# A change to a kernel

A Trainium2 kernel in raw Bass. Each change is traced through the code before it is run; then its result is given, and at the end why.

## The inputs

The reference program's inputs, by name, type and shape:

~~~text
x: float32 [2, 256, 256]
ctx_1024: float32 [2, 4096, 256]
mask_BxS2_bk0: bool [2, 4096]
mask_BxS2_ik0: int32 [2, 4096]
L0_xattn_Wq: float32 [256, 256]
L0_xattn_bq: float32 [256]
L0_xattn_Wk: float32 [256, 256]
L0_xattn_bk: float32 [256]
L0_xattn_Wv: float32 [256, 256]
L0_xattn_bv: float32 [256]
L0_xattn_Wo: float32 [256, 256]
L0_xattn_bo: float32 [256]
L0_attn_scale1: float32 [256]
L0_attn_scale2: float32 [256]
L0_attn_gamma: float32 [256]
L0_attn_qkv_w: float32 [768, 256]
L0_attn_proj_w: float32 [256, 256]
L0_attn_proj_b: float32 [256]
L0_attn_conv1_w: float32 [512, 256]
L0_attn_conv1_b: float32 [512]
L0_attn_conv2_w: float32 [256, 512]
L0_attn_conv2_b: float32 [256]
L0_ffn_w1_w: float32 [1024, 256]
L0_ffn_w1_s: float32 [1024]
L0_ffn_w2_w: float32 [1024, 256]
L0_ffn_w2_s: float32 [1024]
L0_ffn_h1_w: float32 [1024, 1024]
L0_ffn_h1_s: float32 [1024]
L0_ffn_h2_w: float32 [1024, 1024]
L0_ffn_h2_s: float32 [1024]
L0_ffn_w3_w: float32 [256, 1024]
L0_ffn_w3_s: float32 [256]
L1_xattn_Wq: float32 [256, 256]
L1_xattn_bq: float32 [256]
L1_xattn_Wk: float32 [256, 256]
L1_xattn_bk: float32 [256]
L1_xattn_Wv: float32 [256, 256]
L1_xattn_bv: float32 [256]
L1_attn_Wq: float32 [256, 256]
L1_attn_Wk: float32 [256, 256]
L1_attn_Wv: float32 [256, 256]
L1_attn_gamma: float32 [1]
L1_ffn_gate_w: float32 [8, 256]
L1_ffn_w_gate: float32 [8, 128, 256]
L1_ffn_w_up: float32 [8, 128, 256]
L1_ffn_w_down: float32 [8, 256, 128]
L2_xattn_Wq: float32 [256, 256]
L2_xattn_bq: float32 [256]
L2_xattn_Wk: float32 [256, 256]
L2_xattn_bk: float32 [256]
L2_xattn_Wv: float32 [256, 256]
L2_xattn_bv: float32 [256]
L2_attn_W_k: float32 [256, 256]
L2_attn_W_v: float32 [256, 256]
L2_attn_W_o: float32 [256, 256]
L2_ffn_router_w: float32 [256, 8]
L2_ffn_router_b: float32 [8]
L2_ffn_routed_w1: float32 [8, 256, 128]
L2_ffn_routed_w3: float32 [8, 256, 128]
L2_ffn_routed_w2: float32 [8, 128, 256]
L2_ffn_shared_w1: float32 [2, 256, 128]
L2_ffn_shared_w3: float32 [2, 256, 128]
L2_ffn_shared_w2: float32 [2, 128, 256]
L3_xattn_q_w: float32 [256, 256]
L3_xattn_q_b: float32 [256]
L3_xattn_k_w: float32 [256, 256]
L3_xattn_k_b: float32 [256]
L3_xattn_v_w: float32 [256, 256]
L3_xattn_v_b: float32 [256]
L3_attn_Wq: float32 [256, 256]
L3_attn_Wk: float32 [256, 256]
L3_attn_Wv: float32 [512, 256]
L3_attn_Wg: float32 [512, 256]
L3_attn_Wo: float32 [256, 512]
L3_attn_gnorm_w: float32 [128]
L3_ffn_wq: float32 [256, 256]
L3_ffn_bq: float32 [256]
L3_ffn_wk: float32 [256, 256]
L3_ffn_bk: float32 [256]
L3_ffn_wv: float32 [256, 256]
L3_ffn_bv: float32 [256]
L3_ffn_wo: float32 [256, 256]
L3_ffn_bo: float32 [256]
L3_ffn_ln1_g: float32 [256]
L3_ffn_ln1_b: float32 [256]
L3_ffn_ln2_g: float32 [256]
L3_ffn_ln2_b: float32 [256]
L3_ffn_wr: float32 [256, 8]
L3_ffn_w1: float32 [8, 256, 1024]
L3_ffn_b1: float32 [8, 1024]
L3_ffn_w2: float32 [8, 1024, 256]
L3_ffn_b2: float32 [8, 256]
~~~

## The kernel

This version passes the check below. Parts that the changes do not touch are left out, as marked.

~~~python
import itertools
from contextlib import ExitStack
import numpy as np
import concourse.bass as bass
from concourse import mybir
ALU = mybir.AluOpType
ACT = mybir.ActivationFunctionType
F32 = mybir.dt.float32
BF16 = mybir.dt.bfloat16
U8 = mybir.dt.uint8
I32 = mybir.dt.int32
AX = mybir.AxisListType.X
# ... lines 13 to 43 left out
        for name, cols in entries:
# ... lines 45 to 48 left out
WHERE, SPAN, TOTAL = places()
class Silent:
    def then_inc(self, *a):
        return self
# ... lines 53 to 61 left out
    def inc(self, what, *point, by=1):
        what = f"{self.name}_{what}"
        self.count[what] = self.count.get(what, 0) + by
        assert self.at.get(point, (what,))[0] == what, point
        self.latest = self.at[point] = (what, self.count[what])
        return self.semaphore(what), by
# ... lines 68 to 71 left out
    def wait_ge(self, *points):
        need = {}
        for p in points:
            if p is None:
                continue
            what, value = self.at.get(p, (None, 0))
            assert what or type(self.e) is Silent, p
            if value > max(self.seen.get(what, 0), need.get(what, 0)):
                need[what] = value
        for what, value in need.items():
            self.seen[what] = value
            self.e.wait_ge(self.semaphore(what), value)
    def wait_last(self):
        what, value = self.latest
# ... lines 86 to 88 left out
class Banks:
    def __init__(self, has):
        self.has, self.busy, self.rings = has, {}, []
    def ring(self, *slots):
        self.rings.append(Ring(self, slots))
        return self.rings[-1]
# ... lines 95 to 98 left out
    def of(self, *use):
        return self.has.get(use, (0, 1))
class Ring:
    def __init__(self, banks, slots):
        self.banks, self.slots, self.i = banks, slots, 0
    def take(self, use, *gone):
        slot = self.slots[self.i % len(self.slots)]
        self.i += 1
        before = [p for b in slot for p in self.banks.busy.get(b, ())]
        for b in slot:
            self.banks.busy[b] = gone
        assert self.banks.has.setdefault(use, slot) == slot, use
        return slot[0], before
def mm(te, o, pairs, first=True, final=True):
    n = len(pairs)
    for k, (l, r) in enumerate(pairs):
        last = te.matmul(o, l, r, start=first and k == 0, stop=final and k == n - 1, skip_group_check=True)
    return last
def mat(a, kt):
    return a.rearrange("p (k o) -> p k o", k=kt)
def tok(i):
    return slice(i * 128, i * 128 + 128)
def up8(a):
    return a.unsqueeze(2).to_broadcast([128, 4, 8])
def perceiver(nc, pack, x_in, ctx_n, ctx_t, mask0, mask1, rows9, out):
    with ExitStack() as ctx:
        def sb(name, shape, dt=F32):
            return ctx.enter_context(nc.sbuf_tensor(name, shape, dt))
        PS = ctx.enter_context(nc.psum_tensor("PS", [128, 8, 512], F32))
# ... lines 128 to 134 left out
        AR = sb("AR", [128, 15640])
# ... lines 136 to 143 left out
        def view(base, off, *shape):
            n = int(np.prod(shape))
            a = base[:, off:off + n]
            if len(shape) == 2:
                a = a.rearrange("p (a b) -> p a b", b=shape[1])
            if len(shape) == 3:
                a = a.rearrange("p (a b c) -> p a b c", b=shape[1], c=shape[2])
            if len(shape) == 4:
                a = a.rearrange("p (a b c d) -> p a b c d", b=shape[1], c=shape[2], d=shape[3])
            return a
# ... lines 154 to 156 left out
        def sm(*shape):
            n = int(np.prod(shape))
            a = view(SM, sm_at[0], *shape)
            sm_at[0] += n
            assert sm_at[0] < 1150
            return a
        def placed(stage, base, off, first=None, end=None):
# ... lines 164 to 168 left out
            got = {}
# ... lines 170 to 178 left out
        banks = Banks(has)
        PB = banks.ring((0,), (1,), (2,), (3,), (4,), (5,))
        def bank(*use):
            return PS[:, banks.of(*use)[0], :]
# ... lines 183 to 211 left out
        def norm_act(ac, s, rs, name="h"):
# ... lines 213 to 242 left out
        def turn_out(pr, s, name, dst, which):
            for i in range(which, 4, 2):
                pr.wait_ge((name + "_ps", s, i))
                copy = pr.e.copy if which else pr.e.tensor_copy
# ... lines 247 to 293 left out
        def job_half_pe(pe, ring, kind, n, half):
            cols, pairs, first, final = job_halves(kind, n)[half]
# ... lines 296 to 307 left out
        def job_act(ac, kind, n):
            ps = bank("job", kind, n)
# ... lines 310 to 366 left out
        def begin_act(ac, s, rs, name="h"):
# ... lines 368 to 405 left out
        def xattn(s, W, scale, places, masked):
            sm_begin()
            rs_n, st, mv = sm(4), sm(4, 6), sm(4, 2)
            Wq, Wk, Wv = (mat(W[k], 2) for k in ("Wq", "Wk", "Wv"))
            S = [view(AR, places[k], KEYS) for k in range(2)]
            PT = [view(AR, places[2] + 512 * k, 512) for k in range(4)]
            QT = view(AR, places[2], 2, 512)
            OT, CX = HT, Hf.rearrange("p (k t) -> p k t", k=2)
# ... lines 414 to 418 left out
            def pe_part(pe):
# ... lines 420 to 460 left out
                src, Wf, ready = OT, Wv, [("ot", s, i) for i in range(4)]
                if project:
# ... lines 463 to 467 left out
                    src, Wf, ready = CX, mat(W["Wo"], 2), [("cx", s, m) for m in range(2)]
# ... lines 469 to 508 left out
                        ve.tensor_reduce(mxc[:, i, c:c + 1], o, AX, ALU.max).then_inc(*dv.inc("score", "mxc", s, i, c))
# ... lines 510 to 683 left out
        def dve_1(dv):
# ... lines 685 to 698 left out
            for b2, m in bm:
                ps = bank("km", 1, b2, m)
# ... lines 701 to 708 left out
            for b2, m in bm:
                ps, t = bank("at", 1, b2, m), tmp1[:, b2, m * 256:m * 256 + 256]
# ... lines 711 to 722 left out
                ve.tensor_tensor(y, y, HB1[:, i, :], ALU.add).then_inc(*dv.inc("proj", "yh", 1, i))
# ... lines 724 to 783 left out
        for name, cols in PACK["s2"]:
# ... lines 785 to 835 left out
        def act_2(ac):
# ... lines 837 to 846 left out
            for l in range(2):
                for m in range(8):
                    ac.wait_ge(("l_ps", 2, l, m), *[(f"h{l}", 2, k) for k in range(8)])
                    ae.activation(dst[:, m, :], bank("l", 2, l, m), ACT.Gelu,
                                  scale=W2["h1s" if l == 0 else "h2s"][:, m:m + 1]).then_inc(
# ... lines 852 to 894 left out
        def pe_4(pe):
# ... lines 896 to 910 left out
            for i in range(4):
                b, before = PB.take(("s", 4, i), ("p", 4, i))
                pe.wait_ge(*before, *[(n, 4, m) for n, m in fg4])
                mm(te, PS[:, b, 0:256], [(GT4[:, m, tok(i)], FT4[:, m, (i // 2) * 256:(i // 2) * 256 + 256])
                                         for m in range(2)]).then_inc(*pe.inc("score", "s_ps", 4, i))
# ... lines 916 to 922 left out
        def evict_4(pr, which):
            copy = pr.e.copy if which else pr.e.tensor_copy
            for n, m in fg4[which::2]:
                pr.wait_ge((n + "_ps", 4, m))
                copy((FT4 if n == "f" else GT4)[:, m, :], bank(n, 4, m)).then_inc(*pr.inc("proj", n, 4, m))
            for i in range(which, 4, 2):
                pr.wait_ge(("v_ps", 4, i))
                copy(HV4[:, i, :], bank("v", 4, i)[:, 0:256]).then_inc(*pr.inc("proj", "v", 4, i))
        def turned_4(pr, which):
            copy = pr.e.copy if which else pr.e.tensor_copy
            for i in range(which, 4, 2):
                pr.wait_ge(("pt_ps", 4, i))
                copy(PT4[:, i, :], bank("pt", 4, i)[:, 0:256]).then_inc(*pr.inc("turn", "pt", 4, i))
# ... lines 936 to 959 left out
        def act_4(ac):
# ... lines 961 to 965 left out
            for i in range(4):
                ac.wait_ge(("nb", 4, i))
                ac.e.activation(P4[:, i, :], bank("s", 4, i)[:, 0:256], ACT.Exp, bias=nb4[:, i:i + 1],
                                accum_out=sum4[:, i:i + 1]).then_inc(*ac.inc("exp", "p", 4, i))
# ... lines 970 to 1001 left out
        def logits_dve(dv, s, lg, row=None):
# ... lines 1003 to 1009 left out
        def rows8_pe(pe, s, R):
            b, before = PB.take(("rt", s), ("rt", s))
            pe.wait_ge(*before, ("R", s))
# ... lines 1013 to 1015 left out
        def rows8_dve(dv, s, dst):
            dv.wait_ge(("rt_ps", s))
            dv.e.tensor_copy(dst, PS[0:8, banks.of("rt", s)[0], :]).then_inc(*dv.inc("route", "rt", s))
        ACC = [PS[:, 6 + i // 2, (i % 2) * 256:(i % 2) * 256 + 256] for i in range(4)]
        def experts(s, W, n, n_gated, R, RT, work, gate_first):
# ... lines 1021 to 1025 left out
            ready = lambda e: ("h", s, "gated" if gate_first else "row" if e < n_gated else "up", e)
            def pe_part(pe):
# ... lines 1028 to 1038 left out
                def down(e):
                    pe.wait_ge(ready(e))
                    h = HB[e % 3]
                    for i in range(4):
                        z = te.matmul(ACC[i], h[:, tok(i)], W[f"d{e}"], start=e == 0 and i % 2 == 0, stop=e == n - 1,
                                      skip_group_check=True)
# ... lines 1045 to 1047 left out
                rows8_pe(pe, s, R)
                for e in range(n):
                    if e < n_gated:
                        b, before = PB.take(("rb", s, e), ("rb", s, e))
                        pe.wait_ge(*before, ("rt", s))
                        te.matmul(PS[:, b, :], W["esel"][0:8, e * 128:e * 128 + 128], RT, start=True, stop=True,
                                  skip_group_check=True).then_inc(*pe.inc("expert", "rb_ps", s, e))
# ... lines 1055 to 1084 left out
            def act_part(ac):
                ae = ac.e
                for e in range(n):
                    g, rb = GB[e % 2], RB[e % 2]
                    if e < n_gated:
                        ac.wait_ge(("rb_ps", s, e), row_gone(e - 2) if e > 1 else None)
                        ae.copy(rb, bank("rb", s, e)).then_inc(*ac.inc("expert", "rb", s, e))
# ... lines 1092 to 1099 left out
        s5_rs = sm(4)
        lg5, top5, eq5, m5, oh5 = sm(4, 8), sm(4), sm(4, 8), sm(4), sm(4, 8)
        rw5, R5 = sm(4), sm(4, 8)
# ... lines 1103 to 1112 left out
        def dve_5(dv):
# ... lines 1114 to 1119 left out
            dv.e.tensor_tensor(R5, oh5, up8(rw5), ALU.mult).then_inc(*dv.inc("route", "R", 5))
# ... lines 1121 to 1140 left out
        W7, w7_load = placed("s7", AR, 1810)
# ... lines 1142 to 1148 left out
        def split_r_dve(dv, key, x, r, bias, scale, *points):
            dv.wait_ge(*points)
            dv.e.tensor_scalar(r, x, bias, scale, ALU.add, ALU.mult).then_inc(*dv.inc("split", "r", *key))
        def split_p0_act(ac, key, p, r, *points):
            ac.wait_ge(("r", *key), *points)
            ac.e.copy(p, r).then_inc(*ac.inc("split", "p0", *key))
# ... lines 1155 to 1157 left out
        def split_p1_act(ac, key, p, r):
            ac.wait_ge(("rest", *key))
            ac.e.copy(p, r).then_inc(*ac.inc("split", "p1", *key))
        def split_p2_pool(pl, key, p, r, p1):
            pl.wait_ge(("p1", *key))
            pl.wait_last()
            pl.e.tensor_tensor(p, r, p1, ALU.subtract).then_inc(*pl.inc("split", "p2", *key))
        def split_done(*key):
            return [("p0", *key), ("p1", *key), ("p2", *key)]
        def of_unit(u):
            return u // 4, u % 4, slice((u // 4) * 256, (u // 4) * 256 + 256)
        def head_rows(j):
            return slice(32 * j, 32 * j + 32)
# ... lines 1171 to 1176 stand in the diff
                    yield "fold", u - 2
# ... lines 1178 to 1242 stand in the diff
                *pl.inc("fill", "vp", s))
            pl.wait_last()
            pl.e.memset(VP[:, :, 272:288], 1.0).then_inc(*pl.inc("fill", "vp", s))
        def values_pe(pe, s, W_):
            for n in range(4):
                b, before = PB.take(("v", s, n), ("v", s, n))
                pe.wait_ge(*before)
# ... lines 1250 to 1255 left out
        def values_dve(dv, s, VP, row=None):
            for n in range(4):
                dv.wait_ge(("v_ps", s, n), ("vp", s))
                p = by_head(bank("v", s, n)[:, 0:256])
                if row is None:
                    dv.e.tensor_copy(by_head(VP[:, n, :]), p).then_inc(*dv.inc("proj", "v", s, n))
                else:
                    dv.e.tensor_tensor(by_head(VP[:, n, :]), p, by_head(row), ALU.add).then_inc(
                        *dv.inc("proj", "v", s, n))
        sm_begin()
# ... lines 1266 to 1279 stand in the diff
            turn_all(pe, 7, "ht", H, "h")
            jobs_pe(pe, "t7")
            for g in range(4):
                b, before = PB.take(("q", 7, g), ("kp", 7, g))
                pe.wait_ge(*before, *ht_all(7), ("w", 7))
                mm(te, PS[:, b, :], [(Wkp7[:, kt, tok(g)], HT[:, kt, :]) for kt in range(2)], True, False).then_inc(
                    *pe.inc("proj", "q_ps", 7, g))
            for g in range(4):
                pe.wait_ge(("sq", 7, g))
                te.matmul(PS[:, banks.of("q", 7, g)[0], :], W7["nsel"], SQ7[:, g, :], start=False, stop=True,
                          skip_group_check=True).then_inc(*pe.inc("proj", "n_ps", 7, g))
# ... lines 1291 to 1305 stand in the diff
            ve = dv.e
            after(dv, 7)
            norm_dve(dv, 7, X, H, xmv, s7_rs, *x_norm(7))
            turn_out(dv, 7, "ht", HT, 0)
            for g in range(4):
                dv.wait_ge(("n_ps", 7, g))
                ve.tensor_scalar(QP7[:, g, :], bank("q", 7, g), W7["rows"][:, 0:1], W7["rows"][:, 1:2], ALU.mult,
                                 ALU.add).then_inc(*dv.inc("proj", "qp", 7, g))
            for g in range(4):
                dv.wait_ge(("bd_ps", 7, g))
                ve.tensor_tensor(BD7[:, g, :], bank("bd", 7, g)[:, 0:128], W7["bd32"], ALU.mult).then_inc(
                    *dv.inc("proj", "bd", 7, g))
            values_dve(dv, 7, VP7)
# ... lines 1319 to 1322 left out
        def act_7(ac):
            begin_act(ac, 7, s7_rs)
            warm(ac, ACT.Exp)
# ... lines 1326 to 1330 left out
            for g in range(4):
                ac.wait_ge(("qp", 7, g))
                ac.e.activation(KP7[:, g, :], bank("q", 7, g), ACT.Identity, scale=W7["rows"][:, 2:3],
                                bias=W7["rows"][:, 3:4]).then_inc(*ac.inc("proj", "kp", 7, g))
# ... lines 1335 to 1337 left out
        def pool_7(pl):
            after(pl, 7)
            ones_pool(pl, 7, VP7)
# ... lines 1341 to 1352 left out
        s8_rs = sm(4)
        lg8 = sm(4, 8)
        top8, eq8, m8, oh8 = sm(4), sm(4, 8), sm(4), sm(4, 8)
        l8, ex8, R8, den8 = sm(4, 8), sm(4, 8), sm(4, 8), sm(4)
        top8b, eq8b, m8b, oh8b = sm(4), sm(4, 8), sm(4), sm(4, 8)
# ... lines 1358 to 1366 left out
        def dve_8(dv):
# ... lines 1368 to 1386 left out
            ve.reciprocal(den8, den8).then_inc(*dv.inc("route", "rden", 8))
            dv.wait_ge(("rden", 8))
            ve.tensor_tensor(R8, R8, up8(den8), ALU.mult).then_inc(*dv.inc("route", "R", 8))
            dve_experts_8(dv)
            dv.end(8)
        def act_8(ac):
            begin_act(ac, 8, s8_rs)
            warm(ac, ACT.Exp)
# ... lines 1395 to 1397 left out
            ac.e.activation(ex8, ex8, ACT.Exp).then_inc(*ac.inc("route", "ex", 8))
# ... lines 1399 to 1417 left out
        s9_rs = sm(4)
        MX9, mxs9, ri9 = sm(2, 2, 2, 4), sm(2, 2, 2), sm(2, 2, 2)
        t9 = sm(2, 2, 16)
# ... lines 1421 to 1423 left out
        M_ROWS = [slice(64 * e, 64 * e + 49) for e in range(2)]
        R_ROWS = [slice(64 * e, 64 * e + 50) for e in range(2)]
# ... lines 1426 to 1435 left out
        AHEAD = 10
# ... lines 1437 to 1492 left out
        def pe_9(pe):
# ... lines 1494 to 1499 left out
            def best(g, e, b, y):
                b2, pr, _ = of_pair(g // 8)
                c = 2 * (g % 4) + y
                return te.matmul(PS[:, b + y, :], QQ9[M_ROWS[e], pr, 0, tok(2 * b2 + g % 8 // 4)],
                                 KM9[g // 8 % 4][M_ROWS[e], c * 512:c * 512 + 512], start=True, stop=True,
                                 skip_group_check=True)
            def score_bank(p, s, e):
                ring = SR9 if 8 * p + s // 2 + AHEAD < 128 else LR9
# ... lines 1508 to 1510 left out
            def score(p, s, e, b, z, rest):
                _, pr, cols = of_pair(p)
# ... lines 1513 to 1516 left out
            def best_beside(g, e, p, s):
# ... lines 1518 to 1522 left out
                z.then_inc(*pe.inc("best", "best_ps", 9, g, e))
                last.then_inc(*pe.inc("score", "st_ps", 9, p, s, 1 - e))
            def both(p, s):
# ... lines 1526 to 1531 left out
                a.then_inc(*pe.inc("score", "st_ps", 9, p, s, 0))
                b.then_inc(*pe.inc("score", "st_ps", 9, p, s, 1))
            def turn_rows(p):
# ... lines 1535 to 1538 left out
                te.transpose(pb[:, 128:256], MM9[:, p % 2, 1, :], IDB9).then_inc(*pe.inc("turned", "row_ps", 9, p))
            def select(n):
                m, kind = n // 2, n % 2
                got = [PB4.take(("sel", kind, 4 * m + k), ("qr" if kind else "qm", 4 * m + k)) for k in range(4)]
                pe.wait_ge(*[p for _, before in got for p in before], ("p0", 9, "q", m), ("p1", 9, "q", m),
# ... lines 1544 to 1569 left out
            for what, n, k in pair_steps():
# ... lines 1571 to 1585 left out
                if what == "mix":
                    p, s = n // 16, n % 16
                    b2, pr, _ = of_pair(p)
# ... lines 1589 to 1595 left out
        def dve_9(dv):
# ... lines 1597 to 1601 left out
            def best(g, e):
# ... lines 1603 to 1608 left out
            def best_rows(p):
                a = p % 2
                to = MM9[:, a].rearrange("p i (e c) -> p e i c", e=2)
                dv.wait_ge(("best", 9, 8 * p + 7, 0), ("best", 9, 8 * p + 7, 1))
                ve.tensor_reduce(mxs9[:, a], MX9[:, a], AX, ALU.max).then_inc(*dv.inc("best", "mxs", 9, p))
                dv.wait_ge(("mxs", 9, p), ("mm", 9), ("row_ps", 9, p - 2) if p > 1 else None)
                ve.tensor_copy(to[:, :, :, 32], mxs9[:, a]).then_inc(*dv.inc("best", "mm_hi", 9, p))
# ... lines 1616 to 1618 left out
            def turn_rows(p):
                _, pr, cols = of_pair(p)
# ... lines 1621 to 1629 left out
            for what, n, k in itertools.chain(start_steps(), pair_steps()):
# ... lines 1631 to 1638 left out
                if what == "finish":
                    b2, pr, _ = of_pair(n)
                    ps = bank("fin", n)[:, 0:68].rearrange("p (i e r) -> p i e r", i=2, e=2)
# ... lines 1642 to 1654 left out
        def act_9(ac):
# ... lines 1656 to 1663 left out
            def exp(p, s, e):
# ... lines 1665 to 1671 left out
            for what, n, k in start_steps():
                if what == "job":
                    job_act(ac, n, k)
                if what == "select":
                    m, kind = n // 2, n % 2
                    for pr in range(4 * m, 4 * m + 4):
                        ps = bank("sel", kind, pr)[0:114, :]
                        ac.wait_ge(("sel_ps", n))
                        if kind:
                            ae.copy(QQ9[0:114, pr, 1, :], ps).then_inc(*ac.inc("proj", "qr", pr))
                        else:
                            ae.activation(QQ9[0:114, pr, 0, :], ps, ACT.Identity, bias=W9["ones2"][0:114, :]).then_inc(
# ... lines 1684 to 1686 left out
            for what, n, k in pair_steps():
# ... lines 1688 to 1694 left out
                if what == "mix" and n % 16 == 15:
                    p = n // 16
                    ac.wait_ge(("mix", 9, p, 15), ("fin_ps", 9, p - 2) if p > 1 else None)
                    ae.copy(CX9[p % 2], PS[:, 7, 0:256]).then_inc(*ac.inc("mixed", "cx", 9, p))
# ... lines 1699 to 1714 left out
        def fetch_m(sp, p, *points):
            b2, pr, _ = of_pair(p)
            to, name = KM9[p % 4], f"km{p % 4}"
            for e in range(2):
                for row, part in ((0, 0), (16, 0), (33, 1)):
                    row += 64 * e
                    sp.wait_ge(*keys_stored(p), *points)
                    sp.e.dma_start(to[row:row + 16], kd9[part, b2, 32 * pr + 16 * e:32 * pr + 16 * e + 16, :]).then_inc(
                        *sp.lands(name, "km", p))
                if pr < 4:
                    sp.wait_ge(("mask_out",))
                    sp.e.dma_start(to[64 * e + 32:64 * e + 33], md9[b2:b2 + 1, :]).then_inc(*sp.lands(name, "km", p))
        def fetch_r(sp, p, *points):
            b2, pr, _ = of_pair(p)
            to, name = KR_9[p % 3], f"kr{p % 3}"
            for e in range(2):
                for row, part in ((0, 0), (16, 1), (34, 2)):
                    row += 64 * e
                    sp.wait_ge(*keys_stored(p), *points)
                    sp.e.dma_start(to[row:row + 16], kd9[part, b2, 32 * pr + 16 * e:32 * pr + 16 * e + 16, :]).then_inc(
                        *sp.lands(name, "kr", p))
                if p < 3:
                    sp.e.dma_start(to[64 * e + 32:64 * e + 34].bitcast(F32), rows9).then_inc(
                        *sp.lands(name, "kr", p))
        def sync_9(sp):
# ... lines 1740 to 1746 left out
            for what, n, k in pair_steps():
# ... lines 1748 to 1756 left out
                if what == "mix" and n // 16 == 7 and n % 4 == 3:
                    q = n % 16 // 4
                    sp.wait_ge(("mix", 9, 7, 4 * q + 3), *[("stored", "v", j) for j in range(16, 32)])
# ... lines 1760 to 1779 left out
        def pe_10(pe):
# ... lines 1781 to 1799 left out
            for b2, h in bh:
                r = slice(64 * (h % 2), 64 * (h % 2) + 64)
                b, before = PB.take(("at", 10, b2, h), ("at", 10, b2, h))
                pe.wait_ge(*before, *[("rot", n) for n in range(4)])
                for j in range(2):
                    z = te.matmul(PS[:, b, j * 256:j * 256 + 256], RK[r, h // 2, tok(2 * b2 + j)],
                                  RQ[r, h // 2, b2 * 256:b2 * 256 + 256], start=True, stop=True, skip_group_check=True)
                z.then_inc(*pe.inc("score", "at_ps", 10, b2, h))
# ... lines 1808 to 1828 left out
        def dve_10(dv):
# ... lines 1830 to 1842 left out
            for b2, h in bh:
                dv.wait_ge(("at_ps", 10, b2, h))
                ve.tensor_tensor(AT10[:, 4 * b2 + h, :].rearrange("p (j t) -> p j t", j=2),
                                 bank("at", 10, b2, h).rearrange("p (j t) -> p j t", j=2), dec10[:, :, h, :],
                                 ALU.mult).then_inc(*dv.inc("score", "at", 10, b2, h))
# ... lines 1848 to 1878 left out
        def turned_out_10(pr, which):
            copy = pr.e.copy if which else pr.e.tensor_copy
            for i in range(which, 4, 2):
                pr.wait_ge(("ot_ps", 10, i))
                copy(OT10[:, :, tok(i)], bank("ot", 10, i).rearrange("p (h t) -> p h t", h=4)).then_inc(
                    *pr.inc("turn", "ot", 10, i))
        def act_10(ac):
# ... lines 1886 to 1890 left out
            for i in range(4):
                ac.wait_ge(("v_ps", 10, i))
                ae.copy(VV[:, i, :], bank("v", 10, i)).then_inc(*ac.inc("proj", "v", 10, i))
# ... lines 1894 to 1921 left out
            sp.wait_ge(*points)
            sp.e.dma_start(ER[e % 4], pack[:, s0:s0 + 4096]).then_inc(*sp.lands(f"expert{e % 4}", "ew", e))
        def sync_10(sp):
            after(sp, 10)
            sp.e.dma_start(*w11_load).then_inc(*sp.lands("w11", "w", 11))
            for e in range(3):
                load_expert(sp, e)
# ... lines 1929 to 1935 stand in the diff
        dn11, GG11 = sm(4), sm(4, 8)
        X1, X2 = view(CNf, 0, 4, 256), view(CNf, 1024, 4, 256)
        QP11, KP11, CTX11 = (view(CNf, 2048 * k, 4, 512) for k in range(1, 4))
        PT11 = [view(CNf, 8192 + 2048 * k, 4, 512) for k in range(3)]
        RC11 = view(CNf, 14336, 2, 256)
        MM11 = view(CNf, 14848, 2, 2, 128)
        o = SPAN["s11"][1]
# ... lines 1943 to 1948 left out
        pe_attend_11, dve_attend_11, act_attend_11 = attention(
            11, QP11, KP11, VP11, CTX11, PT11, RC11, W11["dsel"], 1.0, lambda u: [("mq", 11, u)], free=("mq", 11, 7))
        B11 = banks.ring((0, 1, 2, 3), (4, 5, 6, 7))
# ... lines 1952 to 1974 left out
        def pe_11(pe):
# ... lines 1976 to 1978 left out
            for g in range(4):
                for w, name in ((Wq11, "qp"), (Wk11, "kp")):
# ... lines 1981 to 1985 left out
            for u in range(9):
                if u < 8:
                    b2, g, cols = of_unit(u)
                    b, before = B11.take(("best", 11, u), ("mq", 11, u))
                    pe.wait_ge(*before, ("qp", 11, g), ("kp", 11, g))
                    for i in range(2):
                        for j in range(4):
                            r = head_rows(j)
                            z = te.matmul(PS[:, b + j, i * 256:i * 256 + 256], QP11[r, g, tok(2 * b2 + i)],
# ... lines 1995 to 2001 stand in the diff
            pe_attend_11(pe)
            for i in range(4):
                b, before = PB.take(("y", 11, i), ("x2", i))
                pe.wait_ge(*before, *[("ctx", 11, 4 * (i // 2) + g) for g in range(4)])
                mm(te, PS[:, b, 0:256], [(CTX11[:, g, tok(i)], Wo11[:, g, :]) for g in range(4)]).then_inc(
                    *pe.inc("proj", "y_ps", 11, i))
# ... lines 2008 to 2016 left out
            te.matmul(blocks, TRIU11, M12, start=True, stop=False, skip_group_check=True)
            for n in range(7):
                first = n + 1 if n < 3 else 4 if n == 3 else n + 1
                row = M12[:, n:n + 1, :].to_broadcast([128, 8 - first, 8])
                z = te.matmul(blocks[:, first:8, :], ONES11, row, start=False, stop=n == 6, skip_group_check=True)
            z.then_inc(*pe.inc("proj", "lo_ps", 11))
            for what, e in expert_steps():
                p = e % 2
                if what == "rows":
                    rows8_pe(pe, 11, GG11)
                    pe.wait_ge(("rt", 11), ("x2", 3))
                    for i in range(4):
                        te.matmul(ACC[i], GT11[:, tok(i)], W11["b2"][0:8, :], start=i % 2 == 0, stop=False,
                                  skip_group_check=True).then_inc(*pe.inc("expert", "acc_b", i))
# ... lines 2031 to 2056 left out
                if what == "combine":
                    pe.wait_ge(("gdt", e), ("yy", e))
                    for i in range(4):
                        z = te.matmul(ACC[i], GDT11[p][:, tok(i)], YY11[p], start=False, stop=e == 7, skip_group_check=True)
                    z.then_inc(*pe.inc("expert", "combined", e))
            pe.end(11)
        def dve_11(dv):
# ... lines 2064 to 2091 left out
            for g in range(4):
                dv.wait_ge(("qp_ps", 11, g))
                ve.tensor_scalar(QP11[:, g, :], bank("qp", 11, g), W11["bq"][:, g:g + 1], 0.25, ALU.add,
                                 ALU.mult).then_inc(*dv.inc("proj", "qp", 11, g))
            values_dve(dv, 11, VP11, W11["bv"])
            def add_row(u):
                b2, g, cols = of_unit(u)
                dv.wait_ge(("row_ps", 11, u))
                ve.tensor_tensor(QP11[:, g, cols], QP11[:, g, cols], bank("best", 11, u)[:, 0:256], ALU.add).then_inc(
# ... lines 2101 to 2116 stand in the diff
                dv.wait_ge(("y_ps", 11, i), ("x1b", i))
                ve.tensor_tensor(X2[:, i, :], bank("y", 11, i)[:, 0:256], X1[:, i, :], ALU.add).then_inc(
                    *dv.inc("x", "x2", i))
            for i in range(4):
                stats_dve(dv, 11, X2, st11b, mv11b, i, "x2", ("x2", i))
            norm_dve(dv, "11b", X2, H, mv11b, s11_rs[2], ("x2_mv", 11, 3), name="h11")
            for i in (0, 2):
# ... lines 2124 to 2127 left out
            logits_dve(dv, 11, lg11)
# ... lines 2129 to 2139 left out
            ve.tensor_reduce(mxl11, lg11, AX, ALU.max).then_inc(*dv.inc("route", "oh_top", 11))
            first_of("oh", lg11, mxl11, eq11, m11, oh11)
            dv.wait_ge(("oh", 11))
            ve.scalar_tensor_tensor(out=l11, in0=oh11, scalar=-3e38, in1=lg11, op0=ALU.mult, op1=ALU.add).then_inc(
# ... lines 2144 to 2147 left out
            ve.tensor_tensor(pr11, lg11, up8(mxl11), ALU.subtract).then_inc(*dv.inc("route", "under", 11))
# ... lines 2149 to 2151 left out
            ve.reciprocal(den11, den11).then_inc(*dv.inc("route", "rden", 11))
            dv.wait_ge(("rden", 11))
# ... lines 2154 to 2166 left out
            for what, e in expert_steps():
# ... lines 2168 to 2173 left out
                if what == "weights":
# ... lines 2175 to 2186 left out
                    ve.tensor_tensor(GG11, k1_11, up8(dn11), ALU.mult).then_inc(*dv.inc("route", "R", 11))
                if what == "rows":
                    rows8_dve(dv, 11, GT11)
                if what == "gates":
                    for i in range(4):
                        dv.wait_ge(("R", 11), ("gdt_ps", e - 2) if e > 1 else ("y_ps", 11, 3))
# ... lines 2193 to 2210 left out
        def act_11(ac):
# ... lines 2212 to 2216 left out
            warm(ac, ACT.Exp)
            for g in range(4):
                ac.wait_ge(("kp_ps", 11, g))
                ae.activation(KP11[:, g, :], bank("kp", 11, g), ACT.Identity, bias=W11["bk"][:, g:g + 1]).then_inc(
                    *ac.inc("proj", "kp", 11, g))
# ... lines 2222 to 2224 left out
            warm(ac, ACT.Exp)
            for i in (1, 3):
                for kt in range(2):
                    ac.wait_ge(("ht_ps", "11b", i))
                    ae.activation(HT[:, kt, tok(i)], bank("ht", "11b", i)[:, tok(kt)], ACT.Identity,
                                  scale=W11["g2"][:, kt:kt + 1], bias=W11["b2n"][:, kt:kt + 1]).then_inc(
                        *ac.inc("turn", "ht", "11b", i))
            ac.wait_ge(("under", 11))
            ae.activation(pr11, pr11, ACT.Exp).then_inc(*ac.inc("route", "ex", 11))
            for what, e in expert_steps():
                p = e % 2
                if what == "dispatch":
                    for kt in range(2):
                        ac.wait_ge(("bt_ps", e), ("hh_ps", e - 2, 1) if e > 1 else ("y_ps", 11, 3))
                        ae.activation(BT11[p][:, kt, :], bank("bt", e)[:, tok(kt)], ACT.Identity,
                                      scale=W11["g2"][:, kt:kt + 1], bias=W11["b2n"][:, kt:kt + 1]).then_inc(
# ... lines 2241 to 2247 left out
                if what == "result":
                    ac.wait_ge(("yy_ps", e), ("combined", e - 2) if e > 1 else None)
                    ae.copy(YY11[p], bank("yy", e)[:, 0:256]).then_inc(*ac.inc("expert", "yy", e))
            end_act(ac, 11)
        def pool_11(pl):
# ... lines 2253 to 2256 left out
            ge.memset(MM11, 0.0).then_inc(*pl.inc("fill", "mm", 11))
# ... lines 2258 to 2347 left out
        banks.again()
        block = ctx.enter_context(nc.Block())
        @block.sync
        def _(eng):
            sync_program(Program("sp", eng, semaphore, at))
        @block.tensor
        def _(eng):
            tensor_program(Program("pe", eng, semaphore, at))
        @block.vector
        def _(eng):
            vector_program(Program("dve", eng, semaphore, at))
        @block.scalar
        def _(eng):
            scalar_program(Program("act", eng, semaphore, at))
        @block.gpsimd
        def _(eng):
# ... lines 2364 to 2383 left out
def _constants():
# ... lines 2385 to 2395 left out
    c["dsel"] = ds
# ... lines 2397 to 2425 left out
def _pack(a):
    R = _rows_to_partitions
# ... lines 2428 to 2432 left out
    L = "L0_xattn_"
    put("s0", Wq=R(a[L + "Wq"]), Wk=R(a[L + "Wk"].T), Wv=R(a[L + "Wv"]), Wo=R(a[L + "Wo"]), bq=_col(a[L + "bq"]),
        bk=_col(a[L + "bk"]), bv=_col(a[L + "bv"]), bo=_row(a[L + "bo"]))
    L = "L0_attn_"
    put("s1", qkv=R(a[L + "qkv_w"].T), proj=R(a[L + "proj_w"].T), conv1=R(a[L + "conv1_w"].T),
        conv2=R(a[L + "conv2_w"].T), s1=_col(a[L + "scale1"]), s2=_col(a[L + "scale2"]), gamma=_row(a[L + "gamma"]),
        pb=_row(a[L + "proj_b"]), c1b=_col(a[L + "conv1_b"]), c2b=_row(a[L + "conv2_b"]))
    L = "L0_ffn_"
    put("s2", w1=R(a[L + "w1_w"].T), w2=R(a[L + "w2_w"].T), w3=R(a[L + "w3_w"].T), w1s=_col(a[L + "w1_s"]),
        w2s=_col(a[L + "w2_s"]), h1s=_col(a[L + "h1_s"]), h2s=_col(a[L + "h2_s"]), w3s=_row(a[L + "w3_s"]))
    for l, n in enumerate(("h1_w", "h2_w")):
        w = a[L + n].T
        for m in range(8):
            g["s2h", f"h{8 * l + m}"] = R(w[:, m * 128:m * 128 + 128])
    for st, L in (("s3", "L1_xattn_"), ("s6", "L2_xattn_")):
        put(st, Wq=R(a[L + "Wq"].T), Wk=R(a[L + "Wk"]), Wv=R(a[L + "Wv"].T), bq=_col(a[L + "bq"]),
            bk=_col(a[L + "bk"]), bv=_row(a[L + "bv"]))
    L = "L1_attn_"
    put("s4", Wq=R(a[L + "Wq"].T), Wk=R(a[L + "Wk"].T), Wv=R(a[L + "Wv"].T),
        gamma=np.broadcast_to(a[L + "gamma"].reshape(1, 1), (128, 1)))
    L = "L1_ffn_"
    put("s5", gate=R(a[L + "gate_w"].T))
    for e in range(8):
        put("s5", **{f"g{e}": R(a[L + "w_gate"][e].T), f"u{e}": R(a[L + "w_up"][e].T), f"d{e}": a[L + "w_down"][e].T})
    L = "L2_attn_"
    put("s7", Wkp=R(_pad_out(a[L + "W_k"].T)), Wk=R(a[L + "W_k"].T), Wvp=R(_pad_out(a[L + "W_v"].T)),
        Wo=_pad_in(a[L + "W_o"].T))
    L = "L2_ffn_"
    put("s8", rw=R(a[L + "router_w"]), rb=_row(a[L + "router_b"], 4))
    for e in range(10):
        k, n = ("routed", e) if e < 8 else ("shared", e - 8)
        put("s8", **{f"g{e}": R(a[f"{L}{k}_w1"][n]), f"u{e}": R(a[f"{L}{k}_w3"][n]), f"d{e}": a[f"{L}{k}_w2"][n]})
    L = "L3_xattn_"
    put("s9", Wq=R(a[L + "q_w"].T), Wk=R(a[L + "k_w"].T), Wv=R(a[L + "v_w"].T), bq=_col(a[L + "q_b"]),
        bk=_col(a[L + "k_b"]), bv=_row(a[L + "v_b"]))
    L = "L3_attn_"
    def swap(w):
        return np.ascontiguousarray(w.reshape(4, 2, 32, 256)[:, ::-1]).reshape(256, 256)
    put("s10", Wq=R(a[L + "Wq"].T), Wqs=R(swap(a[L + "Wq"]).T), Wk=R(a[L + "Wk"].T), Wks=R(swap(a[L + "Wk"]).T),
# ... lines 2472 to 2478 stand in the diff
        bq=_col(_pad_out(a[L + "bq"].reshape(1, 256))), bk=_col(bk), bv=_row(a[L + "bv"]), bo=_row(a[L + "bo"]),
        g1=_col(a[L + "ln1_g"]), b1n=_col(a[L + "ln1_b"]), g2=_col(a[L + "ln2_g"]), b2n=_col(a[L + "ln2_b"]),
        wr=R(a[L + "wr"]), b1=_col(a[L + "b1"].reshape(-1)), b2=b2)
    for e in range(8):
        put("s11e", **{f"w1_{e}": R(a[L + "w1"][e]), f"w2_{e}": R(a[L + "w2"][e])})
    out = np.empty((128, TOTAL), np.float32)
    for stage, entries in PACK.items():
        for name, cols in entries:
            o, _ = WHERE[stage, name]
            v = g[stage, name] if (stage, name) in g else c[name]
            s = SPAN[stage][0] + o
            assert v.shape == (128, cols), (stage, name, v.shape, cols)
            out[:, s:s + cols] = v
# ... lines 2492 to 2517 left out
~~~

## The check

Each version is built for the chip and then run in the instruction-level simulator with its race detector on. The run must end, and the outputs must be finite and agree with the reference within bounds. A version can fail by a data race, a semaphore race, a deadlock, NaN or inf, wrong values, a read of memory that it has not written, or a refusal by the build. The simulator fills memory that was never written with NaN and refuses most reads of bytes that still belong to an earlier tile. The race detector takes semaphore waits and drains, with what follows from them, as order. Queue order serves between TensorE's matmuls and transposes, except in the row-tile case below; on another engine it does not order a compute instruction's write after an earlier compute instruction's read, whatever the distance. It also counts as data races, when nothing orders them, two engines on one PSUM bank and 32-partition quadrant, reads included; two matmuls from different row tiles of one tiling mode into one bank and quadrant; and two Pool instructions in which different Q7 cores both read or both write the same 16 partitions, the cores being counted from each operand's start partition. A wait on an engine's compute instruction covers its earlier compute instructions. Most reads of SBUF or PSUM bytes last written under another tensor's name are refused, padding included.

## Change 1, to the kernel above

~~~diff
--- before.py
+++ after.py
@@ -1171,6 +1171,8 @@
         def attention_steps():
             for u in range(8):
                 yield "score", u
+                if u == 0:
+                    yield "extra", 0
                 if u:
                     yield "mix", u - 1
                 if u > 1:
@@ -1178,65 +1180,64 @@
             yield "mix", 7
             yield "fold", 6
             yield "fold", 7
-        def attention(s, QP, KP, VP, CTX, PT, RC, dsel, scale, ready, AO=None, BD=None, free=None):
-            P1, ST = banks.ring((0,), (1,)), banks.ring((2, 3, 4, 5))
+        def attention(s, QP, KP, VP, CTX, PT, RC, dsel, scale, ready, extra=(None, None), free=None):
+            P1, ST = banks.ring((7,)), banks.ring((0, 1), (2, 3), (4, 5))
             R = len(PT)
             def pe_part(pe):
                 te = pe.e
                 for what, u in attention_steps():
                     b2, g, cols = of_unit(u)
                     if what == "score":
-                        b, before = ST.take(("st", s, u), ("e", s, u, 1))
-                        pe.wait_ge(*before, *ready(u))
+                        got = [ST.take(("st", s, u, y), ("e", s, u, y)) for y in range(2)]
+                        pe.wait_ge(*[p for _, before in got for p in before], *ready(u))
                         for kt in range(2):
                             for j in range(4):
                                 r = head_rows(j)
-                                z = te.matmul(PS[:, b + j, kt * 256:kt * 256 + 256], KP[r, g, tok(2 * b2 + kt)],
-                                              QP[r, g, cols], start=True, stop=True, skip_group_check=True)
+                                z = te.matmul(PS[:, got[j // 2][0] + j % 2, kt * 256:kt * 256 + 256],
+                                              KP[r, g, tok(2 * b2 + kt)], QP[r, g, cols], start=True, stop=True,
+                                              skip_group_check=True)
                         z.then_inc(*pe.inc("attend", "st_ps", s, u))
+                    if what == "extra" and extra[0]:
+                        extra[0](pe, P1)
                     if what == "mix":
-                        pe.wait_ge(("e", s, u, 1), *[("v", s, n) for n in range(4)], ("c", s, u - 2) if u > 1 else free)
+                        pe.wait_ge(("e", s, u, 1), *[("v", s, n) for n in range(4)], ("c", s, u - 1) if u else free)
                         for kt in range(2):
                             for j in range(4):
                                 h = 4 * g + j
-                                z = te.matmul(PS[head_rows(j), 6 + u % 2, 0:256], VP[:, 2 * b2 + kt, 17 * h:17 * h + 32],
+                                z = te.matmul(PS[head_rows(j), 6, 0:256], VP[:, 2 * b2 + kt, 17 * h:17 * h + 32],
                                               PT[u % R][:, j, kt * 256:kt * 256 + 256], start=kt == 0, stop=kt == 1,
                                               skip_group_check=True)
                         z.then_inc(*pe.inc("attend", "mix", s, u))
                     if what == "fold":
-                        b, before = P1.take(("fold", s, u), ("ctx", s, u))
-                        pe.wait_ge(*before, ("c", s, u), ("bd", s, 3) if BD is not None else None)
-                        if BD is not None:
-                            te.matmul(PS[:, b, 0:256], BD[:, g, :], CTX[:, g, cols], start=True, stop=True,
-                                      skip_group_check=True)
+                        b, before = P1.take(("fold", s, u), ("rden", s, u))
+                        pe.wait_ge(*before, ("c", s, u))
                         te.matmul(PS[:, b, 256:512], dsel, CTX[:, g, cols], start=True, stop=True,
                                   skip_group_check=True).then_inc(*pe.inc("attend", "fold_ps", s, u))
             def dve_part(dv):
                 ve = dv.e
                 for what, u in attention_steps():
                     b2, g, cols = of_unit(u)
-                    if what == "mix":
-                        dv.wait_ge(("mix", s, u))
-                        ve.tensor_copy(CTX[:, g, cols], PS[:, 6 + u % 2, 0:256]).then_inc(*dv.inc("attend", "c", s, u))
+                    if what == "extra" and extra[1]:
+                        extra[1](dv)
                     if what == "fold":
                         ps, r = bank("fold", s, u), RC[:, u % 2, :]
                         dv.wait_ge(("fold_ps", s, u))
                         ve.reciprocal(r, ps[:, 256:512]).then_inc(*dv.inc("attend", "rden", s, u))
                         dv.wait_ge(("rden", s, u))
-                        if BD is not None:
-                            ve.scalar_tensor_tensor(out=AO[:, g, cols], in0=ps[:, 0:256], scalar=0.25, in1=r,
-                                                    op0=ALU.mult, op1=ALU.mult).then_inc(*dv.inc("attend", "ctx", s, u))
-                        else:
-                            ve.tensor_tensor(CTX[:, g, cols], CTX[:, g, cols], r, ALU.mult).then_inc(
-                                *dv.inc("attend", "ctx", s, u))
+                        ve.tensor_tensor(CTX[:, g, cols], CTX[:, g, cols], r, ALU.mult).then_inc(
+                            *dv.inc("attend", "ctx", s, u))
             def act_part(ac):
                 for what, u in attention_steps():
+                    b2, g, cols = of_unit(u)
                     if what == "score":
-                        b = banks.of("st", s, u)[0]
                         for y in range(2):
+                            b = banks.of("st", s, u, y)[0]
                             ac.wait_ge(("st_ps", s, u), ("mix", s, u - R) if u >= R else None)
-                            ac.e.activation(PT[u % R][:, 2 * y:2 * y + 2, :], PS[:, b + 2 * y:b + 2 * y + 2, :], ACT.Exp,
+                            ac.e.activation(PT[u % R][:, 2 * y:2 * y + 2, :], PS[:, b:b + 2, :], ACT.Exp,
                                             scale=scale).then_inc(*ac.inc("exp", "e", s, u, y))
+                    if what == "mix":
+                        ac.wait_ge(("mix", s, u))
+                        ac.e.copy(CTX[:, g, cols], PS[:, 6, 0:256]).then_inc(*ac.inc("attend", "c", s, u))
             return pe_part, dve_part, act_part
         def ones_pool(pl, s, VP):
             pl.e.memset(VP[:, :, 0:272].rearrange("p n (h r) -> p n h r", r=17)[:, :, :, 16], 1.0).then_inc(
@@ -1266,14 +1267,27 @@
         s7_rs = sm(4)
         QP7, KP7, CTX7 = (view(CNf, 2048 * k, 4, 512) for k in range(3))
         o = 1810 + SPAN["s7"][1]
-        AO7, RC7 = view(AR, o, 4, 512), view(AR, o + 2048, 2, 256)
+        BW7, RC7 = view(AR, o, 4, 256), view(AR, o + 2048, 2, 256)
         PT7 = [view(CNf, 6144, 4, 512), view(AR, o + 2560, 4, 512)]
         SQ7 = PT7[1]
         VP7, BD7 = view(AR, 0, 4, 288), view(AR, 1152, 4, 128)
         Wkp7, Wk7, Wvp7, Wo7 = mat(W7["Wkp"], 2), mat(W7["Wk"], 2), mat(W7["Wvp"], 2), mat(W7["Wo"], 4)
+        def merged_pe(pe, ring):
+            for y in range(2):
+                b, before = ring.take(("bw", 7, y), ("bw", 7, y))
+                pe.wait_ge(*before, *[("bd", 7, g) for g in range(4)])
+                for k in range(2):
+                    z = pe.e.matmul(PS[:, b, k * 256:k * 256 + 256], BD7[:, 2 * y + k, :], Wo7[:, 2 * y + k, :], start=True,
+                                    stop=True, skip_group_check=True)
+                z.then_inc(*pe.inc("proj", "bw_ps", 7, y))
+        def merged_dve(dv):
+            for y in range(2):
+                dv.wait_ge(("bw_ps", 7, y))
+                dv.e.tensor_scalar(BW7[:, 2 * y:2 * y + 2, :].rearrange("p a b -> p (a b)"), bank("bw", 7, y), 0.25, None,
+                                   ALU.mult).then_inc(*dv.inc("proj", "bw", 7, y))
         pe_attend_7, dve_attend_7, act_attend_7 = attention(
-            7, QP7, KP7, VP7, CTX7, PT7, RC7, W7["dsel"], 0.5, lambda u: [("qp", 7, u % 4), ("kp", 7, u % 4)], AO=AO7,
-            BD=BD7)
+            7, QP7, KP7, VP7, CTX7, PT7, RC7, W7["dsel"], 0.5, lambda u: [("qp", 7, u % 4), ("kp", 7, u % 4)],
+            extra=(merged_pe, merged_dve))
         def pe_7(pe):
             te = pe.e
             begin_pe(pe, 7)
@@ -1291,15 +1305,15 @@
             for g in range(4):
                 b, before = PB.take(("bd", 7, g), ("bd", 7, g))
                 pe.wait_ge(*before)
-                mm(te, PS[:, b, 0:128], [(Wkp7[:, kt, tok(g)], Wvp7[:, kt, tok(g)]) for kt in range(2)]).then_inc(
+                mm(te, PS[:, b, 0:128], [(Wvp7[:, kt, tok(g)], Wkp7[:, kt, tok(g)]) for kt in range(2)]).then_inc(
                     *pe.inc("proj", "bd_ps", 7, g))
             values_pe(pe, 7, Wk7)
             jobs_pe(pe, "s7")
             pe_attend_7(pe)
             for i in range(4):
                 b, before = PB.take(("y", 7, i), ("x", 7, i))
-                pe.wait_ge(*before, *[("ctx", 7, 4 * (i // 2) + g) for g in range(4)])
-                mm(te, PS[:, b, 0:256], [(AO7[:, g, tok(i)], Wo7[:, g, :]) for g in range(4)]).then_inc(
+                pe.wait_ge(*before, *[("ctx", 7, 4 * (i // 2) + g) for g in range(4)], ("bw", 7, 0), ("bw", 7, 1))
+                mm(te, PS[:, b, 0:256], [(CTX7[:, g, tok(i)], BW7[:, g, :]) for g in range(4)]).then_inc(
                     *pe.inc("proj", "y_ps", 7, i))
             pe.end(7)
         def dve_7(dv):
@@ -1929,7 +1943,7 @@
         sm_begin()
         s11_rs = [sm(4) for _ in range(3)]
         st11, mv11, st11b, mv11b = sm(4, 6), sm(4, 2), sm(4, 6), sm(4, 2)
-        mxs11, lg11 = sm(2, 4, 2), sm(4, 8)
+        lg11 = sm(4, 8)
         pr11, mxl11, den11, l11 = sm(4, 8), sm(4), sm(4), sm(4, 8)
         eq11, m11, top11b, eq11b, m11b = sm(4, 8), sm(4), sm(4), sm(4, 8), sm(4)
         k1_11, k2_11, LO11, l2_11 = sm(4, 8), sm(4, 8), sm(4, 8), sm(4, 8)
@@ -1995,7 +2009,7 @@
                                           KP11[r, g, cols], start=True, stop=True, skip_group_check=True)
                     z.then_inc(*pe.inc("best", "best_ps", 11, u))
                 if u:
-                    pe.wait_ge(("neg", 11, u - 1))
+                    pe.wait_ge(("best", 11, u - 1, 0), ("best", 11, u - 1, 1))
                     for i in range(2):
                         z = te.transpose(PS[:, banks.of("best", 11, u - 1)[0], tok(i)], MM11[:, (u - 1) % 2, i, :], ident)
                     z.then_inc(*pe.inc("best", "row_ps", 11, u - 1))
@@ -2101,16 +2115,14 @@
                     *dv.inc("best", "mq", 11, u))
             for u in range(8):
                 b = banks.of("best", 11, u)[0]
+                to = MM11[:, u % 2].rearrange("p i (j r) -> p j i r", r=32)[:, :, :, 16]
                 for y in range(2):
-                    dv.wait_ge(("best_ps", 11, u), ("neg", 11, u - 2) if u > 1 else None)
-                    ve.tensor_reduce(mxs11[:, u % 2, 2 * y:2 * y + 2, :],
+                    dv.wait_ge(("best_ps", 11, u), ("row_ps", 11, u - 2) if u > 1 else ("mm", 11))
+                    ve.tensor_reduce(to[:, 2 * y:2 * y + 2, :],
                                      PS[:, b + 2 * y:b + 2 * y + 2, :].rearrange("p j (i k) -> p j i k", i=2), AX,
                                      ALU.max).then_inc(*dv.inc("best", "best", 11, u, y))
                     if u and y == 0:
                         add_row(u - 1)
-                dv.wait_ge(("best", 11, u, 0), ("best", 11, u, 1), ("row_ps", 11, u - 2) if u > 1 else ("mm", 11))
-                ve.tensor_scalar(MM11[:, u % 2].rearrange("p i (j r) -> p j i r", r=32)[:, :, :, 16], mxs11[:, u % 2], -1.0,
-                                 None, ALU.mult).then_inc(*dv.inc("best", "neg", 11, u))
             add_row(7)
             dve_attend_11(dv)
             for i in range(4):
@@ -2472,7 +2484,7 @@
         Wv=R(a[L + "Wv"].T), Wg=R(a[L + "Wg"].T), Wo=R(a[L + "Wo"].T), gn=_row(a[L + "gnorm_w"]))
     L = "L3_ffn_"
     bk = _pad_out(a[L + "bk"].reshape(1, 256)).reshape(16, 32)
-    bk[:, 16] = 1.0
+    bk[:, 16] = -1.0
     b2 = np.zeros((128, 256), np.float32)
     b2[:8] = a[L + "b2"]
     put("s11", Wq=R(_pad_out(a[L + "wq"])), Wk=R(_pad_out(a[L + "wk"])), Wv=R(a[L + "wv"]), Wo=_pad_in(a[L + "wo"]),
~~~

### Trace

1. The hunks, in order.
- `attention_steps`: a new step `"extra", 0` after score 0.
- `attention`: `P1` becomes bank 7 alone. `ST` becomes the pairs (0,1), (2,3), (4,5), two taken per unit. Mix always writes bank 6 and waits `("c", s, u - 1)`. Fold loses the `BD` matmul and releases on `rden`. The copy into `CTX` moves from VectorE to ScalarE.
- Stage 7: `BW7` replaces `AO7`. `merged_pe` and `merged_dve` are new and use `P1`.
- `pe_7`: the `bd` operands are swapped. `y` reads `CTX7` and `BW7` and waits for `bw`.
- Stage 11: `mxs11` and the `neg` instruction go. The max is written into `MM11` directly, and the transposes wait on `best`.
- `_pack`: `bk[:, 16]` becomes -1.0.

2. Which banks do the scores take? Unit 0 takes (0,1) and (2,3), unit 1 takes (4,5) and (0,1), unit 2 takes (2,3) and (4,5), and unit 7 (takes 14, 15) gets (4,5) and (0,1). Unit 1 waits on `("e", s, 0, 0)` for pair (0,1). Unit 2 waits on `("e", s, 0, 1)` and `("e", s, 1, 0)`. The four row tiles j write `got[j // 2][0] + j % 2`, four different banks. A bank can change row tile between units, as bank 0 goes from j = 0 to j = 2. The wait on `e` follows `st_ps` of the earlier unit, which orders the two writes. ScalarE reads `PS[:, b:b + 2, :]` into `PT[...][:, 2y:2y+2]`, matching heads 2y and 2y+1.

3. Earlier users of banks 0 to 5 are covered, since `take` returns `busy[b]` for each bank. After the attention, `PB.take(("y", ...))` inherits the `e` points in the same way.

4. Bank 6. Mix u waits on `("c", s, u - 1)`, ScalarE's read of bank 6, and the copy waits on `("mix", s, u)`. Writer and reader alternate. The four column tiles write separate quadrants, each with `start=kt == 0`. Mix 0 waits on `free`. In stage 11, `("mq", 11, 7)` is incremented by `add_row(7)`, which follows VectorE's last reduce from banks 4 to 7. In stage 7 `free` is None, as it was before, and the earlier users of bank 6 are left out.

5. Bank 7. The takes are bw0, bw1, fold 0 to fold 7. bw1 waits on `("bw", 7, 0)` and fold 0 on `("bw", 7, 1)`. Fold u waits on `("rden", s, u - 1)`, the only VectorE read of that bank now that the multiply reads SBUF only. In stage 11, fold 0 inherits `("mq", 11, 7)`: best takes alternate, so u = 7 held (4,5,6,7). In stage 7, the first write to bank 7 now comes after score 0 rather than at mix 1. The body of `jobs_pe` and its bank choice are left out, so one open point remains there. Both bw matmuls use `start=True, stop=True` on disjoint columns. The Trainium skill, "PSUM — Partial Sum Buffer", states that the first-matmul flag clears bits and not data, so the first half survives.

6. Can the queues lock? TensorE runs s0, extra, s1, m0, s2, m1, f0, s3, m2, f1 and so on. ScalarE runs e0, e1, c0, e2, c1, and ends e7, c6, c7.
- s2 needs e(0,1) and e(1,0); ScalarE needs only st0 and st1 for these.
- m1 needs c0, which needs m0, already issued.
- e2 needs `("mix", s, 0)` with R = 2, already issued.
- f0 needs c0, which sits before e2 on ScalarE.
- f1 needs rden0 from f0.
- `merged_pe` waits on `bd` 0 to 3 and then `bw` 0. VectorE reaches `merged_dve` after `values_dve`, which needs `v_ps`, issued before the attention, and `vp` from Pool.
- m7, f6, f7 need c6, rden5, c7 and rden6, each produced by something issued earlier.
The calls to `dve_attend_7` and `act_attend_7` are left out. On the printed lines no cycle forms.

7. Semaphores. `c` moves from the counter `dve_attend` to `act_attend`. `inc` prefixes the engine's name, so each counter has one incrementing engine. No printed wait still names `neg`.

8. `CTX` across engines. ScalarE writes `CTX[:, g, cols]` once per unit, and (g, cols) differs for all eight units. The fold matmul reads it after `c`. VectorE multiplies in place after `rden`, which follows `fold_ps`, which follows `c`, so both the write and TensorE's read precede it. `RC[:, u % 2]` is rewritten at u+2. Reciprocal u+2 is issued after VectorE's wait on `rden` u+1. The check counts a wait on an engine's compute instruction as covering its earlier compute instructions, and the multiply of unit u comes before reciprocal u+1. `CTX7` is `CNf` 4096 to 6143, clear of `PT7[0]` at 6144.

9. Is `CTX7` wholly written? Mix covers 128 partitions, four times 32. Rows 17 to 31 of each head hold a neighbour's columns of `VP`, finite. Stage 7 now scales every row by `r`. The old code also multiplied all 128 rows by `r`, so `r` was finite on every row.

10. The algebra of stage 7. A matmul gives lhsT.T @ rhs. Call the old block B[i, j] = mask · sum over k of Wkp[k, i] Wvp[k, j]. The old fold gave AO[j, t] = 0.25 · r[j, t] · sum over i of B[i, j] CTX[i, t], and y = AO.T @ Wo. The swap makes the new `BD7` equal to B transposed if `bd32` is symmetric; its definition is left out. Then BW[i, o] = 0.25 · sum over j of B[i, j] Wo[j, o], and y[t, o] = sum over i of CTX[i, t] r[i, t] BW[i, o]. This equals the old value where r is constant over a head's 32 rows, or over the rows that B does not zero. `dsel` is left out. Stage 11 applies the same `dsel` row by row to `CTX`, which needs the head's denominator on its value rows.

11. `BW7` takes 1024 of the 2048 floats that `AO7` held. `merged_dve` writes both halves, 512 columns each, before `y` waits on both `bw` points. The write comes earlier than the old `AO7` write; the earlier tenants of that range are left out. `tensor_scalar` with one PSUM input and a `None` second scalar has the form of the removed `neg` instruction.

12. Stage 11. `MM11[:, u % 2]` is [128, 2, 128]; rearranged and indexed at r = 16 it is [128, 4, 2], and the slice is [128, 2, 2], matching the reduce over k. The write waits on `("row_ps", 11, u - 2)`, the transpose that read that half, or on `mm`, Pool's memset. TensorE issues best u, then transpose u-1, which needs both reduces of u-1. `add_row(u - 1)` needs row u-1, which needs only those reduces. best u+1 waits on `mq` u-1, reached after reduce (u, 0). The transposes write the first best bank after both reduces have finished. VectorE's work on unit u is in the other four banks.

13. The sign. Query row 16 now receives +max and key row 16 is -1, so the product stays -max. In the best pass query row 16 is still zero from padding, so the max is unchanged.

14. Weighing. No fault shows on the printed lines. The riskiest new access is the single mix bank 6, now read by ScalarE, closed by `("c", s, u - 1) if u else free`. Next come the early bank 7 write in `merged_pe` and the reliance on `bd32` and `dsel`, whose lines are left out. The version is expected to pass.

Verdict before the run: it passes the check (chance of passing: 80 in 100).

### Result

The version passed the check. It also gave the right result on a Trainium2 chip.

## Why change 1 passed

A near version failed with a data race:

~~~text
PsumBankConflict: PSUM bank conflict (core 0): Activation READ(PS) and the earlier PE WRITE(PS) both use PSUM bank 2, partitions 0-31, and nothing orders them: the earlier instruction is PE instruction #1653 and engine Activation is only synchronized with PE instructions through #1652.
Prior Instruction I-2817 :  PE Matmult out=[dt.float32@PS_set+1280:[[4096, 128], [1, 256]]] in=[dt.float32@CN_set:[[16384, 32], [1, 256]], dt.float32@CN_set+2176:[[16384, 32], [1, 128]]] start_tensor_calc=True stop_tensor_calc=True tile_size=(32, 128) tile_position=(0, 0) 
[cut]
~~~

From that version to this one (the hunks that bear on the fault; one other is left out):

~~~diff
--- before.py
+++ after.py
@@ -1171,46 +1171,44 @@
         def attention_steps():
             for u in range(8):
-                yield "score", u, 0
-                yield "score", u, 1
+                yield "score", u
                 if u == 0:
-                    yield "extra", 0, 0
+                    yield "extra", 0
                 if u:
-                    yield "mix", u - 1, 0
+                    yield "mix", u - 1
                 if u > 1:
-                    yield "fold", u - 2, 0
-            yield "mix", 7, 0
-            yield "fold", 6, 0
-            yield "fold", 7, 0
+                    yield "fold", u - 2
+            yield "mix", 7
+            yield "fold", 6
+            yield "fold", 7
         def attention(s, QP, KP, VP, CTX, PT, RC, dsel, scale, ready, extra=(None, None), free=None):
-            P1, ST = banks.ring((0,), (1,)), banks.ring((2, 3, 4, 5))
+            P1, ST = banks.ring((7,)), banks.ring((0, 1), (2, 3), (4, 5))
             R = len(PT)
             def pe_part(pe):
                 te = pe.e
-                for what, u, kt in attention_steps():
+                for what, u in attention_steps():
                     b2, g, cols = of_unit(u)
                     if what == "score":
-                        if kt == 0:
-                            b, before = ST.take(("st", s, u), ("e", s, u, 1))
-                            if u == 0:
-                                pe.wait_ge(*before)
-                        pe.wait_ge(("e", s, u - 1, kt) if u else None, *ready(u))
-                        for j in range(4):
-                            r = head_rows(j)
-                            z = te.matmul(PS[:, b + j, kt * 256:kt * 256 + 256], KP[r, g, tok(2 * b2 + kt)],
-                                          QP[r, g, cols], start=True, stop=True, skip_group_check=True)
-                        z.then_inc(*pe.inc("attend", "st_ps", s, u, kt))
+                        got = [ST.take(("st", s, u, y), ("e", s, u, y)) for y in range(2)]
+                        pe.wait_ge(*[p for _, before in got for p in before], *ready(u))
+                        for kt in range(2):
+                            for j in range(4):
+                                r = head_rows(j)
+                                z = te.matmul(PS[:, got[j // 2][0] + j % 2, kt * 256:kt * 256 + 256],
+                                              KP[r, g, tok(2 * b2 + kt)], QP[r, g, cols], start=True, stop=True,
+                                              skip_group_check=True)
+                        z.then_inc(*pe.inc("attend", "st_ps", s, u))
                     if what == "extra" and extra[0]:
                         extra[0](pe, P1)
                     if what == "mix":
-                        pe.wait_ge(("e", s, u, 1), *[("v", s, n) for n in range(4)], ("c", s, u - 2) if u > 1 else free)
+                        pe.wait_ge(("e", s, u, 1), *[("v", s, n) for n in range(4)], ("c", s, u - 1) if u else free)
                         for kt in range(2):
                             for j in range(4):
                                 h = 4 * g + j
-                                z = te.matmul(PS[head_rows(j), 6 + u % 2, 0:256], VP[:, 2 * b2 + kt, 17 * h:17 * h + 32],
+                                z = te.matmul(PS[head_rows(j), 6, 0:256], VP[:, 2 * b2 + kt, 17 * h:17 * h + 32],
                                               PT[u % R][:, j, kt * 256:kt * 256 + 256], start=kt == 0, stop=kt == 1,
                                               skip_group_check=True)
                         z.then_inc(*pe.inc("attend", "mix", s, u))
                     if what == "fold":
-                        b, before = P1.take(("fold", s, u), ("ctx", s, u))
+                        b, before = P1.take(("fold", s, u), ("rden", s, u))
                         pe.wait_ge(*before, ("c", s, u))
                         te.matmul(PS[:, b, 256:512], dsel, CTX[:, g, cols], start=True, stop=True,
@@ -1230,15 +1228,15 @@
                             *dv.inc("attend", "ctx", s, u))
             def act_part(ac):
-                for what, u, kt in attention_steps():
+                for what, u in attention_steps():
                     b2, g, cols = of_unit(u)
                     if what == "score":
-                        b = banks.of("st", s, u)[0]
-                        half = slice(kt * 256, kt * 256 + 256)
-                        ac.wait_ge(("st_ps", s, u, kt), ("mix", s, u - R) if u >= R else None)
-                        ac.e.activation(PT[u % R][:, :, half], PS[:, b:b + 4, half], ACT.Exp, scale=scale).then_inc(
-                            *ac.inc("exp", "e", s, u, kt))
+                        for y in range(2):
+                            b = banks.of("st", s, u, y)[0]
+                            ac.wait_ge(("st_ps", s, u), ("mix", s, u - R) if u >= R else None)
+                            ac.e.activation(PT[u % R][:, 2 * y:2 * y + 2, :], PS[:, b:b + 2, :], ACT.Exp,
+                                            scale=scale).then_inc(*ac.inc("exp", "e", s, u, y))
                     if what == "mix":
                         ac.wait_ge(("mix", s, u))
-                        ac.e.copy(CTX[:, g, cols], PS[:, 6 + u % 2, 0:256]).then_inc(*ac.inc("attend", "c", s, u))
+                        ac.e.copy(CTX[:, g, cols], PS[:, 6, 0:256]).then_inc(*ac.inc("attend", "c", s, u))
             return pe_part, dve_part, act_part
         def ones_pool(pl, s, VP):
~~~

The easiest place to break was the score banks, which TensorE writes and ScalarE reads. The rule is the check's and the message's: two engines on one bank and quadrant must be ordered. The Trainium skill, "PSUM — Partial Sum Buffer", states the same for the chip, disjoint columns included.

The near version split by column half. ScalarE read `PS[:, b:b + 4, half]` after `("st_ps", s, u, kt)` only, while the `kt` = 1 matmuls wrote columns 256 to 511 of the same four banks after `pe.wait_ge(("e", s, u - 1, kt) if u else None, *ready(u))`, with no wait on this unit's `kt` = 0 read. The message fits: I-2817 is a score matmul, `tile_size=(32, 128)`, at offset 1280 = 2 × 512 + 256, the second half of bank 2. It is #1653, and ScalarE is synchronized through #1652, likely the last `kt` = 0 matmul. The reading instruction is cut; it is likely the first Exp.

This version, like the original kernel, increments `("attend", "st_ps", s, u)` once, after all eight matmuls, so each read follows every write of its unit. Overlap comes from whole bank pairs instead: `ST.take(("st", s, u, y), ("e", s, u, y))` holds the next writer of a pair until its Exp has finished. Bank 6 alternates through `("c", s, u - 1)`.

The trace in hindsight. Step 2 decided it, with the bank pairs and the `e` waits recounted correctly; steps 4 and 5 closed banks 6 and 7. Two details were false, and neither bore on the result. Step 11 gave a `tensor_scalar` with a PSUM input the form of the removed `neg` instruction, but `neg` read `mxs11` in SBUF; the two share only the constant first scalar, the `None` second scalar and `ALU.mult`. Step 9 said that rows 17 to 31 of each head hold a neighbour's columns, but for head 15 they come from columns 272 to 286 of `VP`, which `ones_pool` fills with 1.0.

Step 2 used `st_ps` to order write after write and did not state that its single increment after both `kt` halves also orders ScalarE's read, the point where the near version failed. Step 14 ranked bank 6 above the score banks.

Steps 4, 5, 6, 9, 10 and 11 rested on left-out lines: earlier users of banks 6 and 7, the stage 7 attend calls, `bd32`, `dsel`, the tenants of `BW7`. The check's pass settles the ordering doubts; the right values, also on the chip, settle `bd32` and `dsel` for these inputs.

To carry over. When a change repartitions PSUM to overlap matmuls with another engine's reads, check per bank and quadrant, not per column range, that the reader's wait covers every matmul into that bank and that the bank's next writer waits for the read.
